# A change to a kernel

A Trainium2 kernel in raw Bass. Each change is traced through the code before it is run; then its result is given, and at the end why.

## The inputs

The reference program's inputs, by name, type and shape:

~~~text
L0_attn_x: float32 [2, 1024, 128]
L0_attn_Wq: float32 [128, 128]
L0_attn_bq: float32 [128]
L0_attn_Wk: float32 [128, 128]
L0_attn_bk: float32 [128]
L0_attn_Wv: float32 [128, 128]
L0_attn_bv: float32 [128]
L0_attn_Wo: float32 [128, 128]
L0_attn_bo: float32 [128]
L0_ffn_router_w: float32 [128, 8]
L0_ffn_router_b: float32 [8]
L0_ffn_expert_up: float32 [8, 512, 128]
L0_ffn_expert_down: float32 [8, 128, 512]
L1_attn_norm_w: float32 [128]
L1_attn_x_proj_w: float32 [136, 128]
L1_attn_dt_proj_w: float32 [128, 8]
L1_attn_dt_proj_b: float32 [128]
L1_attn_A_log: float32 [128, 64]
L1_attn_D: float32 [128]
L1_attn_out_proj_w: float32 [128, 128]
L1_ffn_w_router: float32 [128, 8]
L1_ffn_b_router: float32 [8]
L1_ffn_w1: float32 [8, 128, 256]
L1_ffn_b1: float32 [8, 256]
L1_ffn_w2: float32 [8, 256, 128]
L1_ffn_b2: float32 [8, 128]
~~~

## The kernel

This version passes the check below. Parts that the changes do not touch are left out, as marked.

~~~python
from contextlib import ExitStack
import numpy as np
import concourse.bass as bass
from concourse import mybir
ACT = mybir.ActivationFunctionType
ALU = mybir.AluOpType
AX = mybir.AxisListType
F32 = mybir.dt.float32
F32R = mybir.dt.float32r
BF16 = mybir.dt.bfloat16
I32 = mybir.dt.int32
U32 = mybir.dt.uint32
P = 128
D = 128
B, S = 2, 1024
T = B * S
NT = T // P
TB = 512
NTB = T // TB
# ... lines 20 to 26 left out
HR = 64
HP = P // HR
# ... lines 29 to 33 left out
ST_ = S // P
SCALE = HD ** -0.5
MASKED = -1e30
STATE = 64
RANK = 8
CHUNK = 64
RMS_EPS = 1e-6
NM = S // CHUNK
NSTEP = CHUNK
TU = 4
TC = 8
NC = NSTEP // TC
NUN = NSTEP // TU
W = NM * D
HALF = W // 2
RG = 4
KR = 12
RUNS = ((0, 3), (3, 2), (5, 1))
DG = 10
NDG = -(-D // DG)
DBK = 512 // (NM * TU)
BKU = D // DBK
NPART = 3
YP = 2
TI = 4
NI = NSTEP // TI
# ... lines 60 to 84 left out
def build(nc, t_in, scratch, out):
    with ExitStack() as ctx:
# ... lines 87 to 117 left out
        xpw = sb("xpw", [P, RANK + 2 * STATE])
        xpb = sb("xpb", [P, 3 * STATE])
# ... lines 120 to 124 left out
        alog = sb("alog", [P, STATE])
        apart = sb("apart", [P, NPART, STATE], BF16)
# ... lines 127 to 153 left out
        arena = sb("arena", [P, ARENA])
# ... lines 155 to 157 left out
            assert top[0] <= ARENA, top[0]
            return arena[:, top[0] - n:top[0]]
        def at(a0, n):
            assert a0 + n <= ARENA
            return arena[:, a0:a0 + n]
        wup = at(GW0, E * F0).rearrange("p (e f) -> p e f", e=E)
        wdn = at(GW0 + E * F0, E * F0).rearrange("p (e c d) -> p e c d", e=E, d=D)
        stage_f = at(SIDE0, 4096)
        table = at(SIDE0 + 4096, ST_ * D)
        cos, sin = [table[:, n * ST_ * D // 2:(n + 1) * ST_ * D // 2].rearrange("p (i f) -> p i f", i=ST_) for n in range(2)]
        maskf = at(SIDE0 + 4096 + ST_ * D, 2 * P).rearrange("p (a b) -> p a b", a=2)
        kept = SIDE0
        gxt = [at(a0, NTG * D).rearrange("p (i d) -> p i d", d=D) for a0 in (2 * S, 19072)]
        gyg = [at(a0, TOP * HT * D).rearrange("p (k i d) -> p k i d", k=TOP, d=D) for a0 in (SIDE0, 19072 + NTG * D)]
        ghT = at(SIDE0 + 2048, 2 * F0).rearrange("p (a f) -> p a f", a=2)
# ... lines 173 to 178 stand in the diff
        yt = xt
        yg = at(16128, B * HT * D).rearrange("p (b i d) -> p b i d", b=B, d=D)
        hT = at(18176, 2 * F1).rearrange("p (a c n) -> p a c n", a=2, c=F1 // P)
        hrow = at(SIDE0 + 3328, 2 * F1).rearrange("p (a f) -> p a f", a=2)
        xsT = at(SIDE0 + 3840, 2 * P).rearrange("p (a n) -> p a n", a=2)
        up1s = [at(a0, E * F1).rearrange("p (e f) -> p e f", e=E) for a0 in (24320, 4096)]
        dn1s = [at(a0 + E * F1, E * F1).rearrange("p (e c d) -> p e c d", e=E, c=F1 // P) for a0 in (24320, 4096)]
        top[0] = 0
        kzf = carve(2 * T)
        qzf = carve(2 * T)
        qkf = carve(NT * 2 * D)
        qk = qkf.rearrange("p (i c d) -> p i c d", c=2, d=D)
        probT = qkf.rearrange("p (s h q) -> p s h q", s=2, h=HG)
        vflat = carve(T + P)
# ... lines 193 to 210 left out
        czf = carve(2 * TU * NM * 32)
        cz = czf.rearrange("p (s j n) -> p s j n", s=2, j=4)
        aw = carve(D * P // 2).bitcast(BF16).rearrange("p (d n) -> p d n", n=P)
        dts0 = carve(NDG * NM * TC // 2)
# ... lines 215 to 220 left out
        usf = [stage_b[:, n * TI * 4 * D:(n + 1) * TI * 4 * D] for n in (0, 2)]
        bsf = [stage_b[:, n * TI * 4 * P:(n + 1) * TI * 4 * P] for n in (1, 3)]
        us = [f.rearrange("p (t m d) -> p t m d", m=4, d=D) for f in usf]
        bs = [f.rearrange("p (t m n) -> p t m n", m=4, n=P) for f in bsf]
        dts1 = xn[:].rearrange("p i d -> p (i d)")[:, 0:NDG * NM * TC // 2]
        dts = [f.bitcast(BF16).rearrange("p (g n) -> p g n", g=NDG) for f in (dts0, dts1)]
# ... lines 227 to 231 left out
        uparts, bparts = [decayf[1][:, n * NPART * T // 2:(n + 1) * NPART * T // 2].bitcast(BF16).rearrange(
            "p (a n) -> p a n", a=NPART) for n in range(2)]
        dtparts = arena[:, top[0] - 2 * W:top[0] - 2 * W + NPART * T // 2].bitcast(BF16).rearrange(
            "p (k a b n) -> p k a b n", k=NC, a=NPART, b=B)
# ... lines 236 to 246 left out
        apart_step = sem("apart_step")
        alog_exp = sem("alog_exp")
        aw_in = sem("aw_in")
        stored = sem("stored")
        u_out = sem("u_out")
        dt0_out = sem("dt0_out")
        b_out = sem("b_out")
        dt_out = sem("dt_out")
        u_in = [sem("u_in0"), sem("u_in1")]
        b_in = [sem("b_in0"), sem("b_in1")]
        dt_in = [sem("dt_in0"), sem("dt_in1")]
# ... lines 258 to 341 left out
        AT = {k: sem(f"att_{k}") for k in (
            "qkv_done", "qkv_copied", "qkv_taken", "rotated",
            "causal_ready", "pads_ready", "parts", "unit_split", "v_placed", "q_turned0", "q_turned1", "k_turned0", "k_turned1", "returned",
# ... lines 345 to 347 left out
        SC = {k: sem(f"scan_{k}") for k in (
            "rms_ready", "rms_std", "xr_ready", "xr_turned", "xrT_ready", "xn_turned", "xd_ready",
            "zeroed", "lo_done", "loT_ready", "dt_done", "bc_done", "b_rest", "cT_ready", "z_added", "z_ready",
# ... lines 351 to 395 left out
        after = [gelus[1]]
# ... lines 397 to 431 left out
        def _(sp):
# ... lines 433 to 440 left out
            def clear(b):
                for i0, i1 in ((0, 8), (8, 16), (16, NTG)):
                    sp.dma_start(scratch[f"xs{b}"][i0 * P:i1 * P, :].rearrange("(i p) d -> p i d", p=P),
                                 zeros[:, 0:i1 - i0, :]).then_inc(rows_clear[b], 16)
            sp.dma_start(x[:, HT:NT, :], x_dram[:, HT:NT, :]).then_inc(x_in, 16)
            sp.wait_ge(pool_step, 1)
            clear(0)
            for ex in range(0, E, 2):
                sp.dma_start(wup[:, ex:ex + 2], t_in["up0"][:, ex:ex + 2]).then_inc(weights_in, 16)
                sp.dma_start(wdn[:, ex:ex + 2], t_in["dn0"][:, ex:ex + 2]).then_inc(weights_in, 16)
            def gelu_fetch(m, b):
                sp.wait_ge(grows_moved[b], GMOVE * (2 * m + 1))
                if m == 1 and b == 0:
                    sp.wait_ge(AT["max_done"], NSB * NU)
                    sp.wait_ge(AT["st_done"], 2 * NST * (NU - 1))
                if m == 1 and b == 1:
                    sp.wait_ge(AT["proj_added"], NTB)
# ... lines 458 to 463 stand in the diff
                    sp.dma_start(scratch[f"ys{b}"][i0 * P:i1 * P, :].rearrange("(i p) d -> p i d", p=P), gxt[b][:, i0:i1, :]
# ... lines 465 to 470 stand in the diff
            sp.dma_start(rb[1][:], t_in["rb1"].partition_broadcast(P)).then_inc(later_in, 16)
            for dst, name in ((wqkv, "wqkv"), (wo, "wo"), (cos, "cos"), (sin, "sin"), (maskf, "masks")):
                sp.dma_start(dst[:], t_in[name]).then_inc(later_in, 16)
            for n, name in enumerate(("bq", "bk", "bv")):
                sp.dma_start(bqkv[:, n * D:(n + 1) * D], t_in[name].partition_broadcast(P)).then_inc(later_in, 16)
            sp.dma_start(bo[:], t_in["bo"].partition_broadcast(P)).then_inc(later_in, 16)
            for dst, name in ((xpw, "xpw"), (xpb, "xpb"), (dtw, "dtw"), (dtb, "dtb"), (dskip, "dskip"), (opw, "opw"),
                              (alog, "a_log")):
                sp.dma_start(dst[:], t_in[name]).then_inc(later_in, 16)
            sp.dma_start(nw[:], t_in["norm_w"].partition_broadcast(P)).then_inc(later_in, 16)
            gelu_put(0, 0, GSTORES[0:1])
            gelu_fetch(0, 1)
            gelu_put(0, 0, GSTORES[1:])
            gelu_put(0, 1, GSTORES)
            for v in range(NU):
                sp.wait_ge(AT["unit_split"], 2 * v + 2)
                if v >= 2:
                    sp.wait_ge(AT["s_done"], NSB * (v - 1))
                if v >= 3:
                    sp.wait_ge(AT["st_done"], 2 * NST * (v - 2))
# ... lines 491 to 496 stand in the diff
                sp.dma_start(dst, t_in[name]).then_inc(relu_weights_in, 16)
            gelu_put(1, 0, GSTORES[0:2])
            gelu_fetch(1, 1)
            gelu_put(1, 0, GSTORES[2:])
            gelu_put(1, 1, GSTORES)
            def relu_tiles(st):
                m = st["half"] // B
                def fetch(b):
                    sp.wait_ge(rows_moved[b], MOVE * (2 * m + 1))
                    for g, (i0, i1) in enumerate(LOADS):
                        sp.dma_start(xt[:, b, i0:i1, :], scratch[f"xs{b}"][i0 * P:i1 * P, :].rearrange("(i p) d -> p i d", p=P)
                                     ).then_inc(xt_in[b][g], 16)
                def put(b, stores):
                    for i0, i1 in stores:
                        sp.wait_ge(RT["y_copied"], (st["half"] + b) * NTL + i1)
                        sp.dma_start(scratch[f"ys{b}"][i0 * P:i1 * P, :].rearrange("(i p) d -> p i d", p=P), yt[:, b, i0:i1, :]
                                     ).then_inc(ys_in[b], 16)
                fetch(0)
# ... lines 515 to 520 stand in the diff
                    put(0, STORES[2:])
# ... lines 522 to 585 stand in the diff
                    sp.wait_ge(SC["in_done"], 3 * TI * (k - 1))
                    fetch_inputs(k)
                    if k % 2 == 0 and k // 2 + 1 < NC:
                        sp.wait_ge(SC["spread_done"], 2 * BKU * (k // 2))
                        fetch_dt(k // 2 + 1)
                sp.wait_ge(SC["in_done"], 3 * NSTEP)
                sp.wait_ge(SC["spread_done"], NUN * BKU)
                for dst, name in ((up1s[1], "up1"), (dn1s[1], "dn1")):
                    sp.dma_start(dst, t_in[name]).then_inc(relu_weights_in, 16)
                sp.wait_ge(SC["yT_ready"], NUN)
                relu_tiles(relus[1])
            for b in range(B):
# ... lines 598 to 604 stand in the diff
        def task_tensor(e, st, what, g):
            if what == "qkv":
                for i in (2 * g, 2 * g + 1):
                    qkv_tile(e, i)
            elif what == "turn":
                n = st["turn"] + g
                e.wait_ge(LN["xn_ready"], st["norm"] + g + 1)
                if not (isinstance(n, int) and n == 0):
                    e.wait_ge(LN["xnT_ready"], n)
                bank = task_bank(st, what, g)
                if bank == 0:
                    e.wait_ge(AT["proj_added"], NTB // B)
                for j in range(TPB):
                    at = xn_flat[:, bass.ds(xn_at(st, g) + j * P, P)]
                    mm = e.transpose(ps[:, bank, j * P:(j + 1) * P], at, ident[:])
# ... lines 620 to 629 left out
            elif what == "gcount":
# ... lines 631 to 634 left out
                to = ps[:, route_bank(st, g), HT * E:(2 * HT + 1) * E]
                e.matmul(to, before_b[:], chosen[:].rearrange("p i e -> p (i e)"), start=True, stop=False)
                for i in range(HT):
                    mm = e.matmul(to[:, (i + 1) * E:], ones_b[:], chosen[:, i:i + 1, :].to_broadcast([P, HT - i, E]),
# ... lines 639 to 651 left out
            elif what == "rcount":
# ... lines 653 to 655 left out
                to = ps[:, 7, HT * E:(2 * HT + 1) * E]
                e.matmul(to, before_b[:], chosen[:].rearrange("p i e -> p (i e)"), start=True, stop=False)
                for i in range(HT):
                    mm = e.matmul(to[:, (i + 1) * E:], ones_b[:], chosen[:, i:i + 1, :].to_broadcast([P, HT - i, E]),
# ... lines 660 to 676 left out
        def gelu_mixture_tensor(e, st, nxt):
# ... lines 678 to 681 left out
            m, of = st["ghalf"] // B, {}
# ... lines 683 to 685 left out
            for s in range(B * NTG + 2):
# ... lines 687 to 704 left out
                if 1 <= s <= B * NTG:
                    n1 = n - 1
                    b1, i1 = divmod(s - 1, NTG)
                    of[s - 1] = e.value_load(gexpert_of[0:1, b1, i1:i1 + 1], min_val=0, max_val=E - 1)
# ... lines 709 to 716 left out
                if s >= 2:
                    n2, ex = n - 2, of[s - 2]
# ... lines 719 to 726 left out
        def relu_mixture_tensor(e, st, nxt):
# ... lines 728 to 734 left out
            m, of = st["half"] // B, {}
# ... lines 736 to 739 left out
            for first, last in runs:
# ... lines 741 to 743 left out
                for s in range(first, last + 3):
# ... lines 745 to 759 left out
                    if first + 1 <= s <= last:
                        n1 = n - 1
                        b1, i1 = divmod(s - 1, NTL)
                        of[s - 1] = e.value_load(expert_of[0:1, b1, i1:i1 + 1], min_val=0, max_val=E - 1)
                        e.wait_ge(RT["xT_ready"], n1 + 1)
                        at_least(e, RT["h_copied"], n1 - 1)
                        e.matmul(ps[:, n1 % 2, 0:F1], xsT[:, n1 % 2, :], up1[:, bass.ds(of[s - 1], 1), :].rearrange("p e f -> p (e f)"),
# ... lines 767 to 774 left out
                    if s >= first + 3:
                        n3, ex = n - 3, of[s - 3]
                        e.wait_ge(RT["relu_done"], n3 + 1)
                        at_least(e, RT["y_copied"], n3)
                        to = ps[:, 4, 0:P]
                        e.matmul(to, ones_b[0:NPART], b2p[0:NPART, bass.ds(ex, 1), :].rearrange("p e d -> p (e d)"), start=True, stop=False)
                        for c in range(nf):
                            mm = e.matmul(to, hT[:, n3 % 2, c, :],
# ... lines 783 to 789 left out
        def unit_tensor(e, items, u, par, first):
            for what, k, n in items:
# ... lines 792 to 808 left out
                elif what == "s":
# ... lines 810 to 819 left out
                    for m, (i, half) in enumerate(group):
                        rows = slice(h % HP * HR, (h % HP + 1) * HR)
                        mm = e.matmul(ps[:, n % 2, m * w:(m + 1) * w], qT[vp][rows, i, h // HP, :],
                                      kT[v % 3][rows, 4 * half:4 * half + w // P, h // HP, :], start=True, stop=True)
                    mm.then_inc(AT["s_done"], 1)
                elif what == "st":
# ... lines 826 to 833 left out
                    for h in range(2):
                        rows = slice(h * HR, (h + 1) * HR)
                        mm = e.matmul(ps[:, 2 + 2 * pair + h, 0:w], kT[v % 3][rows, j, pair, :],
                                      qm[rows, vp, pair, half * 512 + q0:half * 512 + 512], start=True, stop=True)
# ... lines 838 to 903 left out
        def dt_piece(a, g, m2):
            of = (soft if a else zt)[:, g * TB:(g + 1) * TB].rearrange("p (l m k t) -> p m k l t", l=4, m=2, t=TC)
            return of[:, m2, 1:]
        def dt_part(a, g, m2):
            j0 = m2 * 8 + g % 2 * 4
            return dtparts[:, 1:, a, g // 2, j0 * TC:(j0 + 4) * TC].rearrange("p k (l t) -> p k l t", t=TC)
        def dt0_piece(a, b):
            of = (soft if a else zt)[:, b * S:(b + 1) * S].rearrange("p (j m k t) -> p m k j t", j=8, m=2, t=TC)
            return of[:, :, 0]
        def dt0_part(a, b):
            return dtparts[:, 0, a, b, :].rearrange("p (m j t) -> p m j t", m=2, t=TC)
        def unit_of(bank):
            return bank // BKU, bank % BKU
        def spread_bank(e, n):
# ... lines 918 to 924 stand in the diff
                d = q * DBK + j
                nk = KR * min(DG, D - d // DG * DG)
                of = dts[k % 2][0:nk, d // DG, :].rearrange("p (m t) -> p m t", t=TC)
                mm = e.matmul(ps[:, 4 + n % 2, j * 64:(j + 1) * 64], aw[0:nk, d, :],
                              of[:, :, th * TU:(th + 1) * TU], start=True, stop=True)
            mm.then_inc(SC["spread_done"], 1)
# ... lines 931 to 938 stand in the diff
                    mm = e.matmul(ps[:, r, mm_ * D:(mm_ + 1) * D], bs[k % 2][rows, t % TI, mm_, :],
                                  us[k % 2][rows, t % TI, mm_, :], start=True, stop=True)
                    if mm_ == 3 and r >= 1:
                        mm.then_inc(SC["in_done"], 1)
        def state_out(e, t):
            u, t4 = t // TU, t % TU
            if t4 == 0:
                e.wait_ge(SC["c_placed"], 2 * u + 2)
                if u >= 2:
                    e.wait_ge(SC["yT_ready"], u - 1)
            for mh in range(4):
                for ml in range(4):
                    m = 4 * mh + ml
                    mm = e.matmul(ps[32 * ml:32 * ml + 32, 6 + u % 2, 0:D], cz[:, u % 2, ml, (4 * mh + t4) * 32:(4 * mh + t4 + 1) * 32],
# ... lines 953 to 958 left out
        def scan_tensor(e):
# ... lines 960 to 973 left out
            def rows_b(g):
                if g == 0:
                    e.wait_ge(RT["y_copied"], (relus[0]["half"] + B) * NTL)
                if g >= 2:
                    e.wait_ge(SC["b_cast"], NPART * 2)
                for i in range(TPB * g, TPB * (g + 1)):
                    half = STATE * (1 - i // 8)
# ... lines 981 to 983 left out
            def rows_c(g):
# ... lines 985 to 987 left out
                e.matmul(ps[64 * b:64 * b + 64, c_bank(g), :], xpw[:, RANK + STATE:RANK + 2 * STATE],
                         ut[:, g * TB:(g + 1) * TB], start=True, stop=True).then_inc(SC["bc_done"], 1)
            def b_rest(a, g):
                e.wait_ge(SC["b_cast"], B_CASTS.index((a, g)) + 1)
                e.matmul(ps[:, 4 + g % 2, :], minus_b[:], bparts[:, NPART - 1 - a, g * TB:(g + 1) * TB],
                         start=False, stop=True, skip_group_check=True).then_inc(SC["b_rest"], 1)
            def u_rest(a, g):
                e.wait_ge(SC["u_cast"], U_CASTS.index((a, g)) + 1)
                e.matmul(ps[:, g, :], minus_b[:], uparts[:, a, g * TB:(g + 1) * TB],
# ... lines 997 to 1049 left out
            steps_of(3)
            rows_b(2)
            rows_b(3)
            rows_c(2)
            rows_c(3)
            b_rest(0, 2)
            b_rest(0, 3)
            b_rest(1, 2)
            b_rest(1, 3)
            turn_u(2)
            turn_u(3)
            u_rest(0, 2)
            u_rest(0, 3)
            skip(2)
# ... lines 1064 to 1070 stand in the diff
            inputs(e, 0, (0, 1))
            inputs(e, 0, (2, 3))
            ahead = BKU
            for t in range(NSTEP):
                todo = [n for n in range(ahead, ahead + (5 if t < 4 else 4)) if n < NUN * BKU]
                ahead += len(todo)
                for n in todo[0:1]:
                    spread_bank(e, n)
                if t + 1 < NSTEP:
                    e.wait_ge(SC["added"], 3 * t + 1)
                    inputs(e, t + 1, (0, 1))
                for n in todo[1:2]:
                    spread_bank(e, n)
                for n in todo[2:3]:
                    spread_bank(e, n)
# ... lines 1086 to 1116 left out
        def task_scalar(e, st, what, g):
            if what == "rms":
                e.wait_ge(SC["rms_ready"], g + 1)
                half = slice(g * HT, (g + 1) * HT)
# ... lines 1121 to 1236 left out
                e.copy(vall[:, i, :], ps[:, qkv_bank(i), 2 * D:3 * D]).then_inc(AT["qkv_taken"], 1)
        def attention_scalar(e):
            e.sem_inc(AT["exp_done"], 2)
            e.activation(alog[:], alog[:], ACT.Exp).then_inc(alog_exp, 1)
            def go(items, u, par, at, first=False):
                unit_scalar(e, items, u, par, first)
            go.engine = e
            units(go)
            for g in range(EARLY, NTB):
                e.wait_ge(AT["ctxT_turned"], g + 1)
                e.copy(xnT[:, g * TB:(g + 1) * TB], ps[:, g % 2, :]).then_inc(AT["ctxT_ready"], 1)
        def decay_bank(e, n):
            u, q = unit_of(n)
            d0 = q * DBK
# ... lines 1251 to 1258 stand in the diff
            e.wait_ge(SC["spread_done"], n + 1)
            to = decayf[u % 2].rearrange("p (t m d) -> p t m d", t=TU, d=D)[:, :, :, d0:d0 + DBK]
            e.activation(to, ps[:, 4 + n % 2, :].rearrange("p (d m t) -> p t m d", d=DBK, t=TU), ACT.Exp,
                         scale=-1.0).then_inc(SC["decay_ready"], 1)
        def place_c(e, u):
            if u == 0:
                e.wait_ge(SC["cT_ready"], NTB)
            if u >= 2:
                e.wait_ge(SC["y_done"], TU * (u - 1))
            for b in range(B):
                rows = slice(64 * b, 64 * b + 64)
                to = cz[rows, u % 2, :, 16 * b:16 * b + 15 * 33 + 1:33].rearrange("p l (h t) -> p l h t", t=TU)
                of = cT[rows].rearrange("p (h l t) -> p l h t", h=4, l=4)[:, :, :, u * TU:(u + 1) * TU]
                e.copy(to, of).then_inc(SC["c_placed"], 1)
# ... lines 1273 to 1277 left out
        def state_place(e, u):
            e.wait_ge(SC["y_turned"], u + 1)
            to = yT.rearrange("p (b h l m t) -> p b m h l t", b=B, h=2, l=4, m=2)
            of = ps[:, 6 + u % 2, D:2 * D].rearrange("p (l b m h t) -> p b m h l t", l=4, b=B, m=2, h=2)
            for b in range(B):
                for m2 in range(2):
                    ins = e.copy(to[:, b, m2, :, :, u * TU:(u + 1) * TU], of[:, b, m2])
            ins.then_inc(SC["yT_ready"], 1)
        def scan_scalar(e):
# ... lines 1287 to 1308 left out
            def b_cast(a, g):
                e.wait_ge(SC["bc_done"], BCS.index(("b", g)) + 1)
                at_least(e, SC["b_rest"], U_RESTS.index((a - 1, g)) + 1 if a else 0)
                e.copy(bparts[:, NPART - 1 - a, g * TB:(g + 1) * TB], ps[:, 4 + g % 2, :]).then_inc(SC["b_cast"], 1)
            def c_copy(g):
                e.wait_ge(SC["bc_done"], BCS.index(("c", g)) + 1)
                rows, h = slice(64 * (g // 2), 64 * (g // 2) + 64), g % 2
                to = cT[rows].rearrange("p (m h l t) -> p h m l t", m=2, h=2, l=4)
                e.copy(to[:, h], ps[rows, c_bank(g), :].rearrange("p (l m t) -> p m l t", l=4, m=2)).then_inc(SC["cT_ready"], 1)
# ... lines 1318 to 1325 left out
            def u_cast(a, g):
                e.wait_ge(SC["u_turned"], g + 1)
                at_least(e, SC["u_rest"], U_RESTS.index((a - 1, g)) + 1 if a else 0)
                e.copy(uparts[:, a, g * TB:(g + 1) * TB], ps[:, g, :]).then_inc(SC["u_cast"], 1)
# ... lines 1330 to 1380 left out
            e.wait_ge(SC["zeroed"], 1)
# ... lines 1382 to 1423 left out
        def split_heads(e, finish, u, par, at, which):
            full = {c: heads(rot, at + c * T) for c in which}
            if 0 in which:
                e.memset(qpad[:, par, :, :, AT_MAX:AT_MAX + 3], 0.0)
            for a in range(3):
                for c in which:
                    for n in (Q_PARTS, K_PARTS)[c][a]:
                        ins = e.tensor_copy(pads[c][:, par, :, :, n:n + HD], full[c] if a == 0 else rests[c])
                finish(ins)
                if a < 2:
                    for c in which:
                        n = (Q_PARTS, K_PARTS)[c][a][0]
                        ins = e.tensor_tensor(rests[c], full[c] if a == 0 else rests[c],
                                              pads[c][:, par, :, :, n:n + HD], ALU.subtract)
                    finish(ins)
        def rotate(e, then, b):
            half = D // 2
            t1 = qzf[:, 2 * S:2 * S + ST_ * half].rearrange("p (i f) -> p i f", f=half)
            t2 = qzf[:, 3 * S:3 * S + ST_ * half].rearrange("p (i f) -> p i f", f=half)
            tiles = slice(b * ST_, (b + 1) * ST_)
            for c in range(2):
                even, odd = qk[:, tiles, c, 0::2], qk[:, tiles, c, 1::2]
                for part, (ea, oa) in enumerate(((cos, sin), (sin, cos))):
                    e.tensor_tensor(t1, even, ea[:], ALU.mult)
                    then(e.tensor_tensor(t2, odd, oa[:], ALU.mult))
                    then(e.tensor_tensor(rotv[:, c, tiles, part * half:(part + 1) * half], t1, t2, ALU.subtract))
            e.sem_inc(AT["rotated"], 1)
        @block.gpsimd
        def _(e):
# ... lines 1453 to 1458 left out
            def split(u, par, at):
                done = [0]
                def finish(ins):
                    done[0] += 1
                    ins.then_inc(AT["parts"], 1)
                    e.wait_ge(AT["parts"], 5 * (u - 1) + done[0])
# ... lines 1465 to 1492 left out
            def attention_pool(e):
# ... lines 1494 to 1508 left out
                for a in range(NPART):
                    e.tensor_copy(apart[:, NPART - 1 - a, :], alog[:]).then_inc(apart_step, 1)
                    if a < NPART - 1:
                        e.wait_ge(apart_step, 2 * a + 1)
                        e.tensor_tensor(alog[:], alog[:], apart[:, NPART - 1 - a, :], ALU.subtract).then_inc(apart_step, 1)
                        e.wait_ge(apart_step, 2 * a + 2)
                def pool_go(items, u, par, at, first=False):
                    if not first and u < NU:
                        pool_unit(u, par, at)
                pool_go.engine = e
                units(pool_go)
            def scan_pool(e):
                for t in range(1, NSTEP):
                    u, t4 = t // TU, t % TU
                    for n in range(YP):
                        cols = slice(HALF + n * 512, HALF + (n + 1) * 512)
# ... lines 1525 to 1531 stand in the diff
                        e.tensor_tensor(hsf[t % 3][:, cols], decayf[u % 2][:, t4 * W + cols.start:t4 * W + cols.stop],
                                        hsf[(t - 1) % 3][:, cols], ALU.mult).then_inc(SC["pool_multiplied"], 1)
            def clear_pads():
                for words in padf:
                    ins = e.memset(words, 0.0)
                ins.then_inc(AT["pads_ready"], 1)
                e.wait_ge(AT["pads_ready"], 1)
                e.memset(kpad[:, :, :, :, AT_MAX:AT_MAX + 3], 1.0).then_inc(AT["pads_ready"], 1)
                e.memset(causal[:, 0:3 * P], 0.0)
                e.wait_ge(later_in, LATER)
                e.tensor_copy(causal[:, 3 * P:4 * P], maskf[:, 0, :]).then_inc(AT["causal_ready"], 1)
            def bias_parts():
                b2r, bias = b2p[0:NPART].rearrange("p e d -> p (e d)"), b2w.rearrange("p i d -> p (i d)")
                e.wait_ge(bias_in, 16)
                pool_chain(e.tensor_tensor(low_rows[0:NPART], ident[0:NPART, 1:2], ident[0:NPART, 2:3], ALU.add))
                for rows in (low_rows[0:NPART], ident[0:NPART, 2:3]):
                    pool_chain(e.tensor_copy(b2r, bias))
                    pool_chain(e.tensor_tensor(b2r, b2r, rows.to_broadcast([NPART, E * D]), ALU.mult))
# ... lines 1550 to 1552 left out
            def gelu_scatter(m, b):
# ... lines 1554 to 1556 left out
                for k in range(TOP):
                    for i in range(HT):
                        e.indirect_dma_start(scratch[f"xs{b}"], bass.IndirectOffsetOnAxis(ap=gslot_of[:, b, k, i:i + 1], axis=0),
                                             xn[:, b * HT + i, :], None).then_inc(grows_moved[b], 16)
            def gelu_gather(m, b):
                e.wait_ge(gys_in[b], 16 * len(GSTORES) * (m + 1))
                for k in range(TOP):
                    for i in range(HT):
                        e.indirect_dma_start(gyg[b][:, k, i, :], None, scratch[f"ys{b}"],
# ... lines 1566 to 1577 left out
            def relu_scatter(st, b):
                e.wait_ge(RT["slots_ready"], st["half"] + b + 1)
                for i in range(HT):
                    e.indirect_dma_start(scratch[f"xs{b}"], bass.IndirectOffsetOnAxis(ap=slot_of[:, b, i:i + 1], axis=0),
                                         xn[:, b * HT + i, :], None).then_inc(rows_moved[b], 16)
            def relu_gather(m, b):
                e.wait_ge(ys_in[b], 16 * len(STORES) * (m + 1))
                for i in range(HT):
                    e.indirect_dma_start(yg[:, b, i, :], None, scratch[f"ys{b}"],
                                         bass.IndirectOffsetOnAxis(ap=slot_of[:, b, i:i + 1], axis=0)).then_inc(rows_moved[b], 16)
            def relu_mixture_pool(e, st, nxt):
                m = st["half"] // B
                relu_scatter(st, 0)
                if st is relus[0]:
                    gelu_gather(1, 1)
# ... lines 1593 to 1600 stand in the diff
            e.memset(eps[:], LN_EPS)
            pool_chain(e.memset(zeros, 0.0))
            run_stages(e, attention_pool, scan_pool, gelu_mixture_pool, relu_mixture_pool)
        @block.vector
        def _(e):
            def link(ins):
                chained[0] += 1
                ins.then_inc(chain, 1)
                e.wait_ge(chain, chained[0])
            def task_vector(st, what, g):
                if what in ("rms", "xr"):
                    return scale_vector(what, g)
                if what in ("rpick", "rslots", "rweights", "add"):
                    return route_vector(st, what, g)
# ... lines 1615 to 1639 left out
                elif what == "norm":
# ... lines 1641 to 1648 left out
                    to = (xn_flat, xn_at(st, g))
# ... lines 1650 to 1654 left out
                    for j in range(TPB):
                        ins = e.tensor_scalar(to[0][:, bass.ds(to[1] + j * P, P)], xf[:, bass.ds(g * TB + j * P, P)],
                                              mv[:, j, 0:1], rstd[:, j:j + 1], ALU.subtract, ALU.mult)
                    ins.then_inc(LN["xn_ready"], 1)
            def scale_vector(what, g):
                if what == "rms":
                    half = slice(g * HT, (g + 1) * HT)
# ... lines 1662 to 1829 left out
            def unit_vector(items, u, par, at, first):
                for what, k, n in items:
                    v, vp = u + k, (par + k) % 2
                    if what == "s":
# ... lines 1834 to 1837 left out
                        for m, (i, half) in enumerate(group):
                            at_max = i * HG * 2 + h * 2 + half
                            to, of = maxf[:, at_max:at_max + 1], ps[:, n % 2, m * w:(m + 1) * w]
                            if i // 4 == half:
                                ins = e.tensor_tensor_reduce(masked_s[n % 2][:, m * w:(m + 1) * w], of, causal[:, 4 * P - w:4 * P], 1.0, MASKED,
                                                             ALU.add, ALU.max, to)
                            else:
                                ins = e.tensor_reduce(to, of, AX.X, ALU.max)
# ... lines 1846 to 1866 left out
                    elif what == "oturn":
# ... lines 1868 to 1873 left out
                        b, c0 = at(k) // (ST_ * D), at(k) % (ST_ * D)
                        e.tensor_tensor(
                            ctxv[:, b * ST_ + 4 * n:b * ST_ + 4 * n + 4, c0:c0 + HG * HD].rearrange("p i (h c) -> p i h c", h=HG),
# ... lines 1877 to 1891 left out
            def add_input(t, n):
                banks, cols = ((slice(0, 2), slice(0, HALF)), (2, slice(HALF, HALF + 512)), (3, slice(HALF + 512, W)))[n]
                e.wait_ge(SC["in_done"], 3 * t + n + 1)
                of = ps[:, banks, :].rearrange("p a b -> p (a b)") if n == 0 else ps[:, banks, :]
                to = hsf[t % 3][:, cols]
                if t == 0:
                    e.tensor_copy(to, of).then_inc(SC["added"], 1)
                    return
                if n == 0:
                    e.wait_ge(SC["multiplied"], t)
                else:
                    e.wait_ge(SC["pool_multiplied"], YP * (t - 1) + n)
                e.tensor_tensor(to, to, of, ALU.add).then_inc(SC["added"], 1)
            def decay_state(t):
                u, t4 = t // TU, t % TU
# ... lines 1907 to 1913 stand in the diff
                e.tensor_tensor(hsf[t % 3][:, 0:HALF], decayf[u % 2][:, t4 * W:t4 * W + HALF], hsf[(t - 1) % 3][:, 0:HALF],
                                ALU.mult).then_inc(SC["multiplied"], 1)
            def scan_vector(e):
                st = stage_of["scan"]
                parts = [slice(g * TB, (g + 1) * TB) for g in range(NTB)]
                def z_add(g):
                    e.wait_ge(SC["dt_done"], g + 1)
                    e.tensor_scalar(zt[:, parts[g]], ps[:, g, :], dtb[:, 0:1], None, ALU.add).then_inc(SC["z_added"], 1)
                def dt_first(b):
                    e.wait_ge(SC["dt_ready"], 2 * b + 2)
                    for a in range(NPART):
                        ins = e.tensor_copy(dt0_part(a, b), dt0_piece(a, b))
                        if a < NPART - 1:
                            link(ins)
                            link(e.tensor_tensor(dt0_piece(1, b), dt0_piece(a, b), dt0_part(a, b), ALU.subtract))
                    ins.then_inc(SC["dt0_cast"], 1)
                def b_cast(a, g):
                    e.wait_ge(SC["bc_done"], BCS.index(("b", g)) + 1)
                    at_least(e, SC["b_rest"], U_RESTS.index((a - 1, g)) + 1 if a else 0)
                    e.tensor_copy(bparts[:, NPART - 1 - a, parts[g]], ps[:, 4 + g % 2, :]).then_inc(SC["b_cast"], 1)
                def dt_rest(n, g):
                    e.wait_ge(SC["dt_cast"], DT_CASTS.index((n, g)) + 1)
                    for m2 in range(2):
                        ins = e.tensor_tensor(dt_piece(1, g, m2), dt_piece(n, g, m2), dt_part(n, g, m2), ALU.subtract)
                    ins.then_inc(SC["dt_rest"], 1)
                def dt_sum(g):
                    e.wait_ge(SC["ln_ready"], g + 1)
                    e.wait_ge(SC["z_added"], g + 1)
                    e.scalar_tensor_tensor(out=zt[:, parts[g]], in0=zt[:, parts[g]], scalar=0.0, in1=soft[:, parts[g]],
                                           op0=ALU.max, op1=ALU.add).then_inc(SC["dt_ready"], 1)
                def u_product(g):
                    e.wait_ge(SC["bc_done"], BCS.index(("c", 1 if g < 2 else 3)) + 1)
                    e.wait_ge(SC["dt_ready"], g + 1)
                    e.tensor_tensor(ut[:, parts[g]], zt[:, parts[g]], ut[:, parts[g]], ALU.mult).then_inc(SC["u_ready"], 1)
                def skip_add(g):
                    e.wait_ge(SC["skip_done"], g + 1)
                    e.tensor_tensor(xf[:, parts[g]], xf[:, parts[g]], ps[:, 6 + g % 2, :], ALU.add).then_inc(SC["prep_done"], 1)
# ... lines 1951 to 2021 left out
def kernel(**inputs):
# ... lines 2023 to 2026 left out
    arrays = {
# ... lines 2028 to 2034 left out
        "b1": a("L1_ffn_b1").reshape(E, F1 // P, P).transpose(2, 0, 1),
        "b2": a("L1_ffn_b2").reshape(-1),
        "xpw": a("L1_attn_x_proj_w").T,
        "xpb": np.pad(a("L1_attn_x_proj_w")[RANK:RANK + STATE].T, ((0, 0), (STATE, STATE))),
        "dtw": a("L1_attn_dt_proj_w").T,
        "dtb": a("L1_attn_dt_proj_b").reshape(D, 1), "dskip": a("L1_attn_D").reshape(D, 1),
        "opw": a("L1_attn_out_proj_w").T, "norm_w": a("L1_attn_norm_w"),
        "a_log": a("L1_attn_A_log"),
        "wqkv": np.concatenate([a("L0_attn_Wq"), a("L0_attn_Wk"), a("L0_attn_Wv")], axis=1),
        "bq": a("L0_attn_bq"), "bk": a("L0_attn_bk"), "bv": a("L0_attn_bv"),
        "wo": a("L0_attn_Wo"), "bo": a("L0_attn_bo"),
        **constants(),
    }
    arrays = {f"{k}_dram": np.ascontiguousarray(v) for k, v in arrays.items()}
    nc = bacc.Bacc("TRN2", target_bir_lowering=False, num_devices=1)
# ... lines 2050 to 2057 stand in the diff
    build(nc, t_in, scratch, out)
    r = run(nc, [arrays], core_ids=[0])
    return r.results[0]["out_dram"].reshape(B, S, D)
~~~

## The check

Each version is built for the chip and then run in the instruction-level simulator with its race detector on. The run must end, and the outputs must be finite and agree with the reference within bounds. A version can fail by a data race, a semaphore race, a deadlock, NaN or inf, wrong values, a read of memory that it has not written, or a refusal by the build. The simulator fills memory that was never written with NaN and refuses most reads of bytes that still belong to an earlier tile.

## Change 1, to the kernel above

~~~diff
--- before.py
+++ after.py
@@ -173,6 +173,7 @@
         gwup = at(5120, 2 * F0).rearrange("p (a f) -> p a f", a=2)
         gxT = at(SIDE0 + 3072, 2 * P).rearrange("p (a n) -> p a n", a=2)
         zeros = at(8192, HT * D).rearrange("p (i d) -> p i d", d=D)
+        zeros_b = at(8192, KR * STATE).bitcast(BF16)
         b2w = at(9216, E * D)[0:NPART].rearrange("p (e d) -> p e d", d=D)
         before_f = at(10240, P)
         xt = at(3 * T * 2, B * NTL * D).rearrange("p (b i d) -> p b i d", b=B, d=D)
@@ -458,6 +459,18 @@
                 for g, (i0, i1) in enumerate(GLOADS):
                     sp.dma_start(gxt[b][:, i0:i1, :], scratch[f"xs{b}"][i0 * P:i1 * P, :].rearrange("(i p) d -> p i d", p=P)
                                  ).then_inc(xt_in[b][g], 16)
+            def place_weights():
+                sp.wait_ge(apart_step, 5)
+                sp.wait_ge(stored, 16)
+                for c0, na in RUNS:
+                    for b in range(B):
+                        r0 = 2 * c0 + b
+                        sp.dma_start(scratch["ap"][r0:r0 + 2 * na - 1:2, :, b * STATE:(b + 1) * STATE].rearrange("a d n -> d a n"),
+                                     apart[:, NPART - na:NPART, :]).then_inc(stored, 16)
+            def load_weights():
+                sp.wait_ge(stored, 16 * (1 + B * len(RUNS)))
+                for dg in range(DG):
+                    sp.dma_start(aw[KR * dg:KR * (dg + 1), dg::DG, :], scratch["ap"][:, dg::DG, :]).then_inc(aw_in, 16)
             def gelu_put(m, b, stores):
                 for i0, i1 in stores:
                     sp.wait_ge(GT["y_copied"], (B * m + b) * NTG + i1)
@@ -465,6 +478,8 @@
                                  ).then_inc(gys_in[b], 16)
             gelu_fetch(0, 0)
             clear(1)
+            sp.dma_start(scratch["ap"].rearrange("r d n -> (r d) n").rearrange("(p q) n -> p (q n)", p=P), zeros_b
+                         ).then_inc(stored, 16)
             sp.dma_start(b2w.rearrange("p i d -> p (i d)"), t_in["b2"].partition_broadcast(NPART)).then_inc(bias_in, 16)
             for dst, name in ((rw[1], "rw1"), (b1c, "b1")):
                 sp.dma_start(dst[:], t_in[name]).then_inc(later_in, 16)
@@ -491,6 +506,7 @@
                 for to, pad, turned in ((qT[v % 2], qpad, f"q_turned{v % 2}"), (kT[v % 3], kpad, f"k_turned{v % 2}")):
                     sp.dma_start_transpose(to.rearrange("p i a t -> p (i a) t"),
                                            pad[:, v % 2].rearrange("p i h c -> p (i h c)")).then_inc(AT[turned], 16)
+            place_weights()
             gelu_fetch(1, 0)
             sp.wait_ge(AT["proj_added"], NTB)
             for dst, name in ((up1s[0], "up1"), (dn1s[0], "dn1")):
@@ -515,6 +531,7 @@
                 if st is relus[0]:
                     put(0, STORES)
                     fetch(1)
+                    load_weights()
                 else:
                     put(0, STORES[0:2])
                     fetch(1)
@@ -522,64 +539,51 @@
                 put(1, STORES)
             relu_tiles(relus[0])
             if "scan" in stage_of:
-                sp.wait_ge(apart_step, 5)
-                sp.dma_start(scratch["ap"].rearrange("a d n -> d a n"), apart[:]).then_inc(stored, 16)
-                sp.wait_ge(stored, 16)
-                sp.wait_ge(SC["zeroed"], 2)
-                for c0, na in RUNS:
-                    for dg in range(DG):
-                        for b in range(B):
-                            r0 = KR * dg + 2 * c0 + b
-                            sp.dma_start(aw[r0:r0 + 2 * na - 1:2, dg::DG, b * STATE:(b + 1) * STATE],
-                                         scratch["ap"][NPART - na:NPART, dg::DG, :]).then_inc(aw_in, 16)
+                def fetch_rows(to, name, k, landed):
+                    for r in range(RG):
+                        of = scratch[name][r // 2, TI * k:TI * (k + 1), :, :, r % 2, :]
+                        sp.dma_start(to[k % 2][32 * r:32 * r + KR].rearrange("p (t n) -> p t n", t=TI),
+                                     of.rearrange("t a b n -> (a b) t n")).then_inc(landed[k % 2], 16)
                 def fetch_inputs(k):
-                    for r in range(RG):
-                        m2, hh = r // 2, r % 2
+                    fetch_rows(usf, "u", k, u_in)
+                    fetch_rows(bsf, "b", k, b_in)
+                def fetch_dt(k):
+                    full = D // DG
+                    sp.dma_start(dts[k % 2][0:DG * KR, 0:full, :],
+                                 scratch["dt"][k, 0:full * DG].rearrange("(g d) r n -> (d r) g n", d=DG)).then_inc(dt_in[k % 2], 16)
+                    sp.dma_start(dts[k % 2][0:(D - full * DG) * KR, full, :],
+                                 scratch["dt"][k, full * DG:D].rearrange("d r n -> (d r) n")).then_inc(dt_in[k % 2], 16)
+                def store_rows(name, parts, t0, t1, landed):
+                    for m2 in range(2):
                         for c0, na in RUNS:
-                            rows = slice(32 * r + 2 * c0, 32 * r + 2 * c0 + 2 * na)
-                            for to, name, a0, landed in ((usf, "u", 0, u_in), (bsf, "b", NPART - na, b_in)):
-                                of = scratch[name][m2, TI * k:TI * (k + 1), a0:a0 + na, :, hh, :]
-                                sp.dma_start(to[k % 2][rows].rearrange("p (t n) -> p t n", t=TI),
-                                             of.rearrange("t a b n -> (a b) t n")).then_inc(landed[k % 2], 16)
-                def fetch_dt(k):
-                    for dg in range(DG):
-                        ng = len(range(dg, D, DG))
-                        for c0, na in RUNS:
-                            r0 = KR * dg + 2 * c0
-                            sp.dma_start(dts[k % 2][r0:r0 + 2 * na, 0:ng, :],
-                                         scratch["dt"][dg::DG, k, 0:2 * na, :].rearrange("g r n -> r g n")
-                                         ).then_inc(dt_in[k % 2], 16)
+                            a0 = 0 if name == "u" else NPART - na
+                            sp.dma_start(scratch[name][m2, t0:t1, c0:c0 + na].rearrange("t a b h n -> t a (b h n)"),
+                                         parts[m2 * CHUNK + t0:m2 * CHUNK + t1, a0:a0 + na]).then_inc(landed, 16)
+                nr = len(RUNS)
                 sp.wait_ge(SC["b_cast"], NPART * NTB)
-                for m2 in range(2):
-                    sp.dma_start(scratch["b"][m2, 0:TI].rearrange("t a b h n -> t a (b h n)"),
-                                 bparts[m2 * CHUNK:m2 * CHUNK + TI]).then_inc(stored, 16)
+                store_rows("b", bparts, 0, TI, stored)
                 sp.wait_ge(SC["dt0_cast"], B)
                 for c0, na in RUNS:
-                    sp.dma_start(scratch["dt0"][:, 2 * c0:2 * c0 + 2 * na, :],
+                    sp.dma_start(scratch["dt"][0, :, 2 * c0:2 * c0 + 2 * na, :],
                                  dtparts[:, 0, 0:na].rearrange("p a b n -> p (a b) n")).then_inc(dt0_out, 16)
-                sp.wait_ge(dt0_out, 16 * len(RUNS))
-                full = D // DG
-                sp.dma_start(dts[0][0:DG * KR, 0:full, :],
-                             scratch["dt0"][0:full * DG].rearrange("(g d) r n -> (d r) g n", d=DG)).then_inc(dt_in[0], 16)
-                sp.dma_start(dts[0][0:(D - full * DG) * KR, full, :],
-                             scratch["dt0"][full * DG:D].rearrange("d r n -> (d r) n")).then_inc(dt_in[0], 16)
+                sp.wait_ge(stored, 16 * (1 + 4 * nr))
+                fetch_rows(bsf, "b", 0, b_in)
+                sp.wait_ge(dt0_out, 16 * nr)
+                fetch_dt(0)
                 sp.wait_ge(SC["u_cast"], NPART * NTB)
-                for m2 in range(2):
-                    sp.dma_start(scratch["u"][m2, 0:TI].rearrange("t a b h n -> t a (b h n)"),
-                                 uparts[m2 * CHUNK:m2 * CHUNK + TI]).then_inc(stored, 16)
-                sp.wait_ge(stored, 16 * 5)
-                fetch_inputs(0)
+                store_rows("u", uparts, 0, TI, stored)
+                sp.wait_ge(stored, 16 * (1 + 6 * nr))
+                fetch_rows(usf, "u", 0, u_in)
                 sp.wait_ge(SC["dt_cast"], NPART * NTB)
-                sp.dma_start(scratch["dt"].rearrange("d k r n -> d (k r n)"),
-                             dtparts.rearrange("p k a b n -> p (k a b n)")).then_inc(dt_out, 16)
-                for name, parts, landed in (("u", uparts, u_out), ("b", bparts, b_out)):
-                    for m2 in range(2):
-                        sp.dma_start(scratch[name][m2, TI:CHUNK].rearrange("t a b h n -> t a (b h n)"),
-                                     parts[m2 * CHUNK + TI:(m2 + 1) * CHUNK]).then_inc(landed, 16)
-                sp.wait_ge(u_out, 16 * 2)
-                sp.wait_ge(b_out, 16 * 2)
+                for c0, na in RUNS:
+                    sp.dma_start(scratch["dt"][1:, :, 2 * c0:2 * c0 + 2 * na, :].rearrange("k d r n -> d k (r n)"),
+                                 dtparts[:, 1:, 0:na].rearrange("p k a b n -> p k (a b n)")).then_inc(dt_out, 16)
+                store_rows("u", uparts, TI, CHUNK, u_out)
+                store_rows("b", bparts, TI, CHUNK, b_out)
+                sp.wait_ge(u_out, 16 * 2 * nr)
+                sp.wait_ge(b_out, 16 * 2 * nr)
                 fetch_inputs(1)
-                sp.wait_ge(dt_out, 16)
+                sp.wait_ge(dt_out, 16 * nr)
                 sp.wait_ge(SC["xn_turned"], NTB)
                 fetch_dt(1)
                 for k in range(2, NI):
@@ -598,7 +602,7 @@
                 sp.wait_ge(RT["added"], (relus[-1]["half"] + b + 1) * HT)
                 sp.dma_start(out.rearrange("(i p) d -> p i d", p=P)[:, b * HT:(b + 1) * HT, :], x[:, b * HT:(b + 1) * HT, :]
                              ).then_inc(stored, 16)
-            sp.wait_ge(stored, 16 * (5 + B))
+            sp.wait_ge(stored, 16 * (1 + 6 * len(RUNS) + B))
         xn_flat = xn[:].rearrange("p i d -> p (i d)")
         def xn_at(st, g):
             return g * TB if st["kind"] in ("scan", 0, 1) else 0
@@ -918,7 +922,7 @@
             u, q = unit_of(n)
             k, th = u * TU // TC, u % (TC // TU)
             if q == 0 and th == 0:
-                e.wait_ge(dt_in[k % 2], 16 * 2 if k == 0 else 16 * (2 - 2 * (k % 2) + DG * len(RUNS) * ((k + 1) // 2)))
+                e.wait_ge(dt_in[k % 2], 16 * 2 * (k // 2 + 1))
             if n >= 2:
                 e.wait_ge(SC["decay_ready"], n - 1)
             for j in range(DBK):
@@ -931,8 +935,8 @@
         def inputs(e, t, banks):
             k = t // TI
             if t % TI == 0 and 0 in banks:
-                e.wait_ge(u_in[k % 2], 16 * RG * len(RUNS) * (k // 2 + 1))
-                e.wait_ge(b_in[k % 2], 16 * RG * len(RUNS) * (k // 2 + 1))
+                e.wait_ge(u_in[k % 2], 16 * RG * (k // 2 + 1))
+                e.wait_ge(b_in[k % 2], 16 * RG * (k // 2 + 1))
             for mm_ in range(4):
                 for r in banks:
                     rows = slice(32 * r, 32 * r + KR)
@@ -1064,7 +1068,7 @@
             u_rest(1, 2)
             u_rest(1, 3)
             skip(3)
-            e.wait_ge(aw_in, 16 * DG * len(RUNS) * B)
+            e.wait_ge(aw_in, 16 * DG)
             for n in range(BKU):
                 spread_bank(e, n)
             e.wait_ge(SC["prep_done"], NTB)
@@ -1251,8 +1255,8 @@
             if q == 0 and u == 0:
                 e.wait_ge(SC["skip_done"], NTB)
             if q == 0 and u == 1:
-                e.wait_ge(b_out, 16 * 2)
-                e.wait_ge(u_out, 16 * 2)
+                e.wait_ge(b_out, 16 * 2 * len(RUNS))
+                e.wait_ge(u_out, 16 * 2 * len(RUNS))
             if q == 0 and u >= 2:
                 e.wait_ge(SC["multiplied"], TU * (u - 1) - 1)
                 e.wait_ge(SC["pool_multiplied"], YP * (TU * (u - 1) - 1))
@@ -1525,7 +1529,7 @@
                         if t4 == 0 and n == 0 or t == 1 and n == 0:
                             e.wait_ge(SC["decay_ready"], BKU * (u + 1))
                         if t == 1 and n == 0:
-                            e.wait_ge(dt_out, 16)
+                            e.wait_ge(dt_out, 16 * len(RUNS))
                         if t >= 3 and n == 0:
                             e.wait_ge(SC["y_done"], t - 2)
                         e.wait_ge(SC["added"], 3 * (t - 1) + 2 + n)
@@ -1593,8 +1597,7 @@
                     relu_gather(0, 0)
                 relu_scatter(st, 1)
                 if st is relus[0]:
-                    for area in (czf, aw):
-                        e.memset(area, 0.0).then_inc(SC["zeroed"], 1)
+                    e.memset(czf, 0.0).then_inc(SC["zeroed"], 1)
                 else:
                     relu_gather(m, 0)
                 relu_gather(m, 1)
@@ -1907,7 +1910,7 @@
                 if t4 == 0 or t == 1:
                     e.wait_ge(SC["decay_ready"], BKU * (u + 1))
                 if t == 1:
-                    e.wait_ge(dt_out, 16)
+                    e.wait_ge(dt_out, 16 * len(RUNS))
                 if t >= 3:
                     e.wait_ge(SC["y_done"], t - 2)
                 e.wait_ge(SC["added"], 3 * (t - 1) + 1)
@@ -2050,8 +2053,8 @@
     t_in = {k[:-5]: nc.dram_tensor(k, v.shape, mybir.dt.from_np(v.dtype), kind="ExternalInput").ap()
             for k, v in arrays.items()}
     out = nc.dram_tensor("out_dram", (T, D), F32, kind="ExternalOutput").ap()
-    shapes = {"dt": (D, NC, NPART * B, NM * TC), "u": (2, CHUNK, NPART, B, 2, 4 * D), "b": (2, CHUNK, NPART, B, 2, 4 * P), "dt0": (D, KR, NM * TC),
-              "ap": (NPART, D, STATE)}
+    shapes = {"dt": (NC, D, KR, NM * TC), "u": (2, CHUNK, KR // B, B, 2, 4 * D), "b": (2, CHUNK, KR // B, B, 2, 4 * P),
+              "ap": (KR, D, B * STATE)}
     scratch = {k: nc.dram_tensor(f"{k}_parts", v, BF16, kind="Internal").ap() for k, v in shapes.items()}
     scratch.update({f"{k}{b}": nc.dram_tensor(f"{k}{b}_rows", (NTG * P, D), F32, kind="Internal").ap()
                     for k in ("xs", "ys") for b in range(B)})
~~~

### Trace

1. The diff, in order.
   - `zeros_b`: a bf16 view of arena words 8192 to 8960.
   - `place_weights` and `load_weights`: SP DMAs from `apart` to `scratch["ap"]`, and from there to `aw`; semaphores `stored` and `aw_in`.
   - A DMA of zeros into `scratch["ap"]` after `clear(1)`.
   - `place_weights()` after the attention loop, and `load_weights()` inside `relu_tiles(relus[0])`.
   - The old scan prologue goes, with its waits on `apart_step` and `SC["zeroed"]` 2. `fetch_rows`, `fetch_dt` and `store_rows` replace it.
   - New counts for the final `stored`, `dt_in`, `u_in`, `b_in`, `aw_in`, `b_out`, `u_out` and `dt_out`.
   - The Pool memset covers `czf` only.
   - Scratch shapes change: `dt`, `u`, `b` and `ap` are regrouped and `dt0` is gone.

2. `zeros_b` size. KR*STATE = 12*64 = 768 words, or 1536 bf16 per partition. `scratch["ap"]` is 12*128*128 = 196608 elements, and over 128 partitions that is 1536. `zeros` spans HT*D = 8*128 = 1024 words from 8192, so the view lies inside memory that Pool memsets before `pool_step` reaches 1, which SP waits for. Shapes and initial content agree.

3. Lifetime of `zeros_b`. Does anything keep words 8192 to 8960 until the DMA has read them? `qkf` is carved third, after 4096 + 4096 words, so it covers 8192 to 12288 and attention writes it. The DMA's only increment is on `stored`, and its first printed waiter is SP in `place_weights`, after the attention loop. No direct completion wait protects the `qk` writers. Later 128-partition DMAs on SP feed `later_in`; the Trainium skill's DMA page says that a semaphore increment lands after every earlier write of that SDMA engine, and a transfer over 128 partitions uses all 16 engines. A full `later_in` wait would therefore imply completion on the chip. Whether the detector credits that is not shown, so this is a possible race.

4. `stored` counts. The zeros give 1. `place_weights` adds 3 runs * 2 batches = 6, for 7; `load_weights` waits 16*(1+6) = 112. `store_rows("b")` adds 2*3 = 6, for 13; the wait is 16*(1+12) = 208. `store_rows("u")` brings 19; the wait is 16*19 = 304. The two output DMAs give 21, and the last wait is 16*(19+2). Each wait needs the full sum issued so far, so a partial increment cannot satisfy it.

5. `place_weights` indices. First trip: c0=0, na=3, b=0, rows 0, 2, 4, columns 0 to 64, from `apart[:, 0:3]`. Middle: c0=3, na=2, b=1, rows 7 and 9, columns 64 to 128, from `apart[:, 1:3]`. Last: c0=5, na=1, b=1, row 11. All 12 rows get their own batch half, and the other half stays zero. `apart_step` 5 matches three copies and two subtractions. DRAM `ap` is complete and correctly ordered.

6. The other fetch counts. `u_in` and `b_in` get RG = 4 DMAs per fetch, and `16 * RG * (k // 2 + 1)` agrees. `fetch_dt` issues two per k, so 32*(k//2+1) agrees. `dt_out` gets 3, and `u_out` and `b_out` get 2*3 each; every printed waiter follows. In `store_rows`, the destination with c0=3, na=2 is [t, 2, 512], matching `parts[..., a0:a0+2]` of width 512. `scratch["dt"][1:, :, 0:6, :]` flattens r and n to 6*128 = 768, and `dtparts[:, 1:, 0:3]` flattens a, b, n to 3*2*128 = 768. These close.

7. `aw`, the removed memset. Who writes each element that `spread_bank` reads? The read is `aw[0:nk, d, :]` with `nk = KR * min(DG, D - d // DG * DG)`. For d=0, nk=120: rows 0 to 119 of column block 0. The moving operand is `dts[k % 2][0:nk, d // DG, :]`, whose rows come from `"(g d) r n -> (d r) g n"`: row 12*(d%10)+r, so all ten channels of a group are present together. The result for d alone is right only if `aw` is zero in the rows of the nine other channels.

8. The writes in `load_weights`: `aw[KR*dg:KR*(dg+1), dg::DG, :]` from `scratch["ap"][:, dg::DG, :]`.
   - dg=0: rows 0 to 11, d = 0, 10, ..., 120.
   - dg=5: rows 60 to 71, d = 5, 15, ..., 125.
   - dg=9: rows 108 to 119, d = 9, ..., 119.

   For d=0 only rows 0 to 11 are written; rows 12 to 119 are not. The DRAM zeros repair only the off-batch halves inside those 12 rows.

9. Could another line clear them? The old code did so with `for area in (czf, aw): e.memset(area, 0.0)`, and SP waited for `SC["zeroed"]` 2. The new line is `e.memset(czf, 0.0)`. `Act` still waits for `zeroed` 1, which concerns `czf`. No printed line writes zeros across `aw` after the earlier stages. `aw` is an arena carve of 128*128/2 = 8192 words, and the arena is reused by attention and the mixtures in float32. The exact offset is in lines left out. However, `up1s[1]` at 4096 is loaded only after the scan's `spread_done`, which suits an `aw` starting there. That would cover old `qzf`, `qkf` and mixture rows.

10. Effect. The 108 unwritten rows per d hold earlier float32 data read as bf16 pairs. The low half of a float32 is mostly arbitrary mantissa bits; an all-ones exponent, meaning NaN or inf, occurs about once in 256, and other patterns are enormous. Each d multiplies 108 rows by 128 columns of them, and a NaN spreads through its PSUM column. Unwritten words would hold the simulator's NaN fill. `decay_bank` then applies `ACT.Exp` with `scale=-1.0`: NaN stays NaN, and a large negative sum gives inf. Those enter `hsf` and the output. Finite but wrong decays would need every stale half-word to be harmless.

11. Order on `aw`: `e.wait_ge(aw_in, 16 * DG)` is 160 for ten DMAs, so PE reads after the load. The ordering holds and the content does not.

12. Weighing: the missing off-diagonal zeros of `aw` corrupt every spread on every schedule. The unguarded `zeros_b` read comes earlier but may be counted as ordered through the later SP transfers. Wrong finite values come next in likelihood. The forecast is NaN or inf out of the decay exponentials.

Verdict before the run: it produces NaN or inf (chance of passing: 4 in 100).

### Result

The version produced NaN or inf.

~~~text
NonfiniteError: arena has 13 nan elements, 0.08463541666666667%
~~~

## Trying a fix

Steps 7 to 10 found it. The message's 13 NaNs at 0.0846% mean 15360 elements: 120 rows by 128 columns, one `aw[0:nk, d, :]` operand. The repair restores the `aw` clearing and makes SP wait for it before `load_weights` writes the diagonal.

~~~diff
--- before.py
+++ after.py
@@ -470,4 +470,5 @@
             def load_weights():
                 sp.wait_ge(stored, 16 * (1 + B * len(RUNS)))
+                sp.wait_ge(SC["zeroed"], 2)
                 for dg in range(DG):
                     sp.dma_start(aw[KR * dg:KR * (dg + 1), dg::DG, :], scratch["ap"][:, dg::DG, :]).then_inc(aw_in, 16)
@@ -1598,5 +1599,6 @@
                 relu_scatter(st, 1)
                 if st is relus[0]:
-                    e.memset(czf, 0.0).then_inc(SC["zeroed"], 1)
+                    for area in (czf, aw):
+                        e.memset(area, 0.0).then_inc(SC["zeroed"], 1)
                 else:
                     relu_gather(m, 0)
~~~

Pool clears all of `aw` at its old place, and the ten loads follow `zeroed` 2, so off-diagonal rows are zero. No wait cycle appears: `fetch(1)` already needs the scatter just before the memset, and the memset itself waits for nothing. The counts stay as before. The remaining risk is a race in what the NaN kept from running, or on the restored memset. Chance of passing: 84 in 100.

The patched version passed the check.

The run confirms the repair for the check; the patched version was not run on a chip. It cures the fault: the blocks outside each channel's twelve rows are zero again. It gives up the narrowing of the Pool memset to `czf`, and the loads wait for Pool. The early load stays inside `relu_tiles(relus[0])`. `load_weights()` could also stand after that call, behind the same wait.

## Why change 1 failed

A matmul sums over all partitions of the block it reads, so rows that no load writes need zeros of their own. That follows from `aw[0:nk, d, :]` and the ten channels in `dts`. Before the change, the memset of `aw` and SP's wait for `SC["zeroed"]` 2 supplied them. The chip would be harmed too (not run): stale rows times the other channels' values enter each sum.

The trace in hindsight. The forecast was right, and by the right cause. Steps 7 and 8 decided it.

Step 6 is false in "[t, 2, 512]" and "of width 512": b, h and n merge to 2*2*512 = 2048, the T columns of `uparts`. The shapes still match.

Step 10 is false in "a NaN spreads through its PSUM column": `aw` is the stationary operand, so a NaN at row k, column m reaches output partition m, in all 64 columns that the matmul writes. Its "108 unwritten rows per d" holds for d below 120 only; the last eight channels have `nk` = 96 and 84 unwritten rows.

Step 12's "NaN or inf out of the decay exponentials" is false as to place: the message names the `arena` operand, ahead of `Exp`.

Step 9's offset of `aw` is a guess from left-out lines; step 3's ordering through `later_in` rests on waits not shown. The patched version keeps the `zeros_b` DMA, so the check raised no objection there; this settles nothing about the chip.

To carry over. When a change drops a memset, compare the elements that the remaining writes cover together with the full block that each later instruction reads.
